# A change to a kernel

A Trainium2 kernel in raw Bass. Each change is traced through the code before it is run; then its result is given, and at the end why.

## The inputs

From the reference program:

~~~python
kernel_name = 'mk_adaln_d2_jaxref_r8_8c9f8e'
~~~

The reference program's inputs, by name, type and shape:

~~~text
L0_attn_x: float32 [8, 512, 128]
L0_attn_Wc_down: float32 [128, 64]
L0_attn_Wq_up: float32 [64, 128]
L0_attn_Wkv_up: float32 [64, 16]
L0_attn_Wc_proj: float32 [128, 128]
L0_ffn_Wr: float32 [128, 8]
L0_ffn_W1: float32 [8, 128, 512]
L0_ffn_b1: float32 [8, 512]
L0_ffn_W2: float32 [8, 512, 128]
L0_ffn_b2: float32 [8, 128]
L0_c: float32 [8, 128]
L0_wmod: float32 [128, 768]
L1_attn_W_qkv: float32 [128, 384]
L1_attn_ln_gamma: float32 [8]
L1_attn_ln_beta: float32 [8]
L1_attn_W_proj: float32 [128, 128]
L1_attn_b_proj: float32 [128]
L1_ffn_W_r: float32 [128, 128]
L1_ffn_W_k: float32 [128, 128]
L1_ffn_W_v: float32 [128, 128]
L1_ffn_mu_r: float32 [128]
L1_ffn_mu_k: float32 [128]
L1_c: float32 [8, 128]
L1_wmod: float32 [128, 768]
~~~

## The kernel

This version passes the check below. Parts that the changes do not touch are left out, as marked.

~~~python
from contextlib import ExitStack
import concourse.bass as bass
from concourse import mybir
F32 = mybir.dt.float32
BF16 = mybir.dt.bfloat16
I32 = mybir.dt.int32
ALU = mybir.AluOpType
ACT = mybir.ActivationFunctionType
AX_X = mybir.AxisListType.X
P = 128
NB, T, D = 8, 512, 128
NT = T // P
NTILE = NB * NT
NH, DH = 16, 8
LAT = 64
NE, DI = 8, 512
CAP = 1024
NC_DI = DI // P
NS = CAP // P
ROW = D + NE
EPS = 1e-5
BIG = 1.0e30
PARTS = 3
NPR = PARTS * PARTS * DH
KR = 96
KM = KR + PARTS
QB = 3
NSTEP = 10
STEPS = [(g, i) for g in range(NT) for i in range(g + 1)]
W1WIN = 64
DIGITS = 15
UNROLL = 5
NCH = 6
def max_groups():
    out = []
    for g in range(NT):
        per = 512 // (P * (g + 1))
        out += [(g, list(range(h, h + per))) for h in range(0, NH, per)]
    return out
GROUPS = max_groups()
NGRP = len(GROUPS)
HEAD_STEPS, BODY_STEPS = 1, 8
SLOTS = 4
def spread_groups():
    cost = [P * (g + 1) * len(hs) + 150 for g, hs in GROUPS]
    out = {(s, x): [] for s in range(NSTEP) for x in range(SLOTS)}
    n = (HEAD_STEPS + BODY_STEPS) * SLOTS
    acc = 0
    for k, c in enumerate(cost):
        s, x = divmod(min(int(acc / sum(cost) * n), n - 1), SLOTS)
        if s < HEAD_STEPS:
            out[NSTEP - HEAD_STEPS + s, x].append((2, k))
        else:
            out[s - HEAD_STEPS, x].append((1, k))
        acc += c
    return out
PLACES = spread_groups()
CHUNKS = [[k for x in range(SLOTS) for k in PLACES[s, x]] for s in range(NSTEP)]
class Shared:
    pass
class Misc:
    def __init__(self, order, banks):
        self.banks = banks
        self.index = {u: k for k, u in enumerate(order)}
    def __contains__(self, u):
        return u in self.index
    def bank(self, u):
        return self.index[u] % self.banks
    def full(self, u):
        return self.index[u] // self.banks + 1
MISC0 = {1: [("bc", -1)], 2: [("hT", 2)], 3: [("lat", 2)], 4: [("q", 2)], 5: [("k", 2)], 6: [("v", 2), ("h2", -2)],
         7: [("m", 1), ("lg", -2)], 8: [("pj", -1)]}
LEAD, TAIL = 2, 2
MIDDLE = 3
def misc_order(sched):
    return [(kind, n + o) for n in range(-LEAD, NB + TAIL) for s in range(NSTEP)
            for kind, o in sched.get(s, []) if 0 <= n + o < NB]
def build(nc, ins, out):
    ctx = ExitStack()
    with ctx:
        program(nc, ctx, ins, out)
def program(nc, ctx, ins, out, stop_after=None):
    def sb(name, shape, dt=F32):
        return ctx.enter_context(nc.sbuf_tensor(name, shape, dt))
    def sem(name):
        return ctx.enter_context(nc.semaphore(name))
    mid = ExitStack()
    a0 = ExitStack()
    def sbm(name, shape, dt=F32):
        return mid.enter_context(nc.sbuf_tensor(name, shape, dt))
    def sb0(name, shape, dt=F32):
        return a0.enter_context(nc.sbuf_tensor(name, shape, dt))
    def dram(name, shape, dt):
        return nc.dram_tensor(name, shape, dt, kind="Internal").ap()
    d_q = [dram(f"d_q{i}", [PARTS, DH, NH, T], BF16) for i in range(2)]
    d_k = [dram(f"d_k{i}", [PARTS, DH, T], BF16) for i in range(2)]
    d_m = [dram(f"d_m{i}", [PARTS, 64, P], BF16) for i in range(2)]
    d_y = [dram(f"d_y{i}", [4, DH + 1, 4, T], F32) for i in range(2)]
    d_r = [dram(f"d_r{i}", [NH, T], F32) for i in range(2)]
    d_tab = dram("d_tab", [NB * T, ROW], F32)
    d_acc = dram("d_acc", [NB * T, D], F32)
    bank = [a0.enter_context(nc.psum_tensor(f"bank{i}", [P, 512], F32)) for i in range(4)]
    ps_s = [a0.enter_context(nc.psum_tensor(f"ps_s{i}", [P, 1024], F32)) for i in range(2)]
    ps_mx, ps_y, ps_misc = bank[0:2], bank[2], bank[3]
    X = sb("X", [P, NTILE, D])
    ident = sb("ident", [P, P])
    identb = sb("identb", [P, P], BF16)
    maskT = sb("maskT", [P, P], BF16)
    neghalf = sb("neghalf", [P, NT])
    onehot = sb("onehot", [NB, NB, P])
    modT = sb("modT", [P, 2, NCH, NB])
    modR = sb("modR", [NB, 2, NCH * D])
    zrow = sb("zrow", [P, D])
    biti = sb("biti", [P, DIGITS, 3], I32)
    bitf = sb("bitf", [P, DIGITS])
    WT = sb("WT", [P, 3, D])
    GG = sb("GG", [P, NB, 3, D])
    WPG = sb("WPG", [P, NB, D])
    WVG = sb("WVG", [P, NB, D])
    BPG = sb("BPG", [P, NB, D])
    m1 = sb("m1", [P, 2])
    gmean = sb("gmean", [P, 2 * NH])
    w_qkv = sb("w_qkv", [P, 3 * D])
    w_proj = sb("w_proj", [P, D])
    b_proj = sb("b_proj", [P, D])
    w_cm = sb("w_cm", [P, 3, D])
    mu = sb("mu", [P, 2])
    gamma = sb("gamma", [P, 1])
    beta = sb("beta", [P, 1])
    SC = sbm("SC", [P, NE, NTILE])
    w1 = sbm("w1", [P, NE, DI])
    w2 = sbm("w2", [P, NE, NC_DI, D])
    b1T = sbm("b1T", [P, NE, NC_DI])
    cT = sb0("cT", [P, 2, NB])
    sT_e = sb0("sT_e", [P, 2, NB])
    siluT = sb0("siluT", [P, 2, NB])
    wmod = sb0("wmod", [P, 2, NCH * D])
    gtmp = sb0("gtmp", [NB, 2, 2, D])
    w_down = sb0("w_down", [P, LAT])
    w_q = sb0("w_q", [LAT, D])
    w_kv = sb0("w_kv", [LAT, 2 * DH])
    w_cp = sb0("w_cp", [P, D])
    w_r = sb0("w_r", [P, NE])
    Q = [sb0(f"Q{i}", [P, NH, T], BF16) for i in range(QB)]
    K = [sb0(f"K{i}", [P, T], BF16) for i in range(QB)]
    VE = [sb0(f"VE{i}", [P, NT, 32]) for i in range(QB)]
    PR = [sb0(f"PR{i}", [P, 4, 512]) for i in range(2)]
    MX = [sb0(f"MX{i}", [P, 64]) for i in range(2)]
    stat = sb0("stat", [P, NT, 6])
    mv = [sb0(f"mv{i}", [P, NT, 2]) for i in range(2)]
    ve = sb0("ve", [P, NT])
    rs = [sb0(f"rs{i}", [P, NT]) for i in range(2)]
    xn = sb0("xn", [P, NT, D])
    hT = sb0("hT", [P, T])
    latT = sb0("latT", [LAT, T])
    qs = sb0("qs", [P, PARTS, T], BF16)
    qr = sb0("qr", [P, T])
    ks = sb0("ks", [DH, PARTS, T], BF16)
    kr = sb0("kr", [DH, T])
    ms = sb0("ms", [64, PARTS, P], BF16)
    mr = sb0("mr", [64, P])
    ysb = [sb0(f"ysb{i}", [P, 512]) for i in range(2)]
    yt = sb0("yt", [P, T])
    lc = sb0("lc", [P, NH * T // P])
    rc = sb0("rc", [P, NH * T // P])
    rl = sb0("rl", [P, T])
    yn = sb0("yn", [P, T])
    wg = sb0("wg", [P, D])
    cbsb = [sb0(f"cbsb{i}", [P, 2, D]) for i in range(2)]
    stat2 = sb0("stat2", [P, NT, 6])
    mv2 = sb0("mv2", [P, NT, 2])
    ve2 = sb0("ve2", [P, NT])
    rs2 = sb0("rs2", [P, NT])
    xn2 = sb0("xn2", [P, NT, D])
    tab = sb0("tab", [P, NT, ROW])
    h2T = sb0("h2T", [P, T])
    lgm = sb0("lgm", [P, NT])
    lge = sb0("lge", [P, NT, NE])
    lgx = sb0("lgx", [P, NT, NE])
    lgs = sb0("lgs", [P, NT])
    lgr = sb0("lgr", [P, NT])
    s_x = [sem(f"x_loaded{b}") for b in range(NB)]
    s_w = sem("weights_loaded")
    s_lw = sem("late_weights_loaded")
    s_phase = sem("phase_done")
    s_cst, s_cst2 = sem("consts_cleared"), sem("consts_ready")
    s_mod_e, s_silu, s_modps, s_modR = sem("mod_exp"), sem("silu_ready"), sem("mod_ps_full"), sem("mod_rows_done")
    names = ["sT_full", "exp_done", "pv_done", "mx_full", "red_done", "misc_full", "misc_free",
             "mv_rdy", "rs_rdy", "xn_rdy", "q1_rdy", "q2_rdy", "q3_rdy", "k1_rdy", "k2_rdy", "k3_rdy",
             "m_rdy", "y_ev", "rc_rdy", "yn_rdy", "cb_rdy", "mv2_rdy", "rs2_rdy", "xn2_rdy", "h2_rdy", "lgx_rdy", "tab_rdy"]
    S = {n: sem("a0_" + n) for n in names}
    dnames = ["q_st0", "q_st1", "k_st0", "k_st1", "q_in0", "q_in1", "m_st", "m_in0", "m_in1", "y_st0", "y_st1",
              "yt_in", "lc_in", "r_st", "rl_in", "tab_st"]
    DS = {n: sem("a0_" + n) for n in dnames}
    s_act, s_dve, s_pool = sem("act_chain"), sem("dve_chain"), sem("pool_chain")
    weights = [
        (cT[:, 0, :], ins["L0_c"].rearrange("b d -> d b")), (cT[:, 1, :], ins["L1_c"].rearrange("b d -> d b")),
        (wmod[:, 0, :], ins["L0_wmod"]), (wmod[:, 1, :], ins["L1_wmod"]),
        (w_down[:, :], ins["L0_attn_Wc_down"]), (w_q[:, :], ins["L0_attn_Wq_up"]), (w_kv[:, :], ins["L0_attn_Wkv_up"]),
        (w_cp[:, :], ins["L0_attn_Wc_proj"]), (w_r[:, :], ins["L0_ffn_Wr"]),
    ]
    N_W = len(weights)
    def per_head(name):
        return bass.AP(ins[name].tensor, 0, [[0, NH], [1, DH], [1, 1]])
    late_weights = [
        (w_qkv[:, :], ins["L1_attn_W_qkv"]), (w_proj[:, :], ins["L1_attn_W_proj"]),
        (b_proj[:, :], bass.AP(ins["L1_attn_b_proj"].tensor, 0, [[0, P], [1, D]])),
        (w_cm[:, 0, :], ins["L1_ffn_W_r"]), (w_cm[:, 1, :], ins["L1_ffn_W_k"]), (w_cm[:, 2, :], ins["L1_ffn_W_v"]),
        (mu[:, 0:1], ins["L1_ffn_mu_r"].rearrange("(p o) -> p o", o=1)),
        (mu[:, 1:2], ins["L1_ffn_mu_k"].rearrange("(p o) -> p o", o=1)),
        (gamma[:, :], per_head("L1_attn_ln_gamma")), (beta[:, :], per_head("L1_attn_ln_beta")),
        (w1[:, :, :], ins["L0_ffn_W1"].rearrange("e d f -> d e f")),
        (b1T[:, :, :], ins["L0_ffn_b1"].rearrange("e (c p) -> p e c", p=P)),
    ] + [(w2[:, e, :, :], ins["L0_ffn_W2"][e].rearrange("(c p) d -> p c d", p=P)) for e in range(NE)]
    block = a0.enter_context(nc.Block())
    M0 = Misc(misc_order(MISC0), 1)
    chains = {}
    def link(eng, s, ins):
        chains[id(s)] = chains.get(id(s), 0) + 1
        ins.then_inc(s, 1)
        eng.wait_ge(s, chains[id(s)])
    def barrier(eng, k):
        eng.drain().then_inc(s_phase, 1)
        eng.wait_ge(s_phase, 5 * k)
    def bc(ap, shape):
        return ap.to_broadcast(shape)
    @block.tensor
    def _(pe):
        pe.wait_ge(s_w, 16 * N_W)
        pe.wait_ge(s_silu, 1)
        for l in range(2):
            for c in range(NCH):
                last = nc.tensor.matmul(ps_misc[:, (l * NCH + c) * NB:(l * NCH + c + 1) * NB],
                                        wmod[:, l, c * D:(c + 1) * D], siluT[:, l, :], start=True, stop=True)
        last.then_inc(s_modps, 1)
        for l in range(2):
            for h in range(2):
                last = nc.tensor.matmul(ps_s[l][0:NB, h * 512:h * 512 + 384], siluT[:, l, :],
                                        wmod[:, l, h * 384:(h + 1) * 384], start=True, stop=True)
        last.then_inc(s_modps, 1)
        barrier(pe, 1)
        def acquire(u):
            if M0.index[u] >= 1:
                pe.wait_ge(S["misc_free"], M0.index[u])
        def scores_T(b, s, half):
            g, i = STEPS[s]
            if b == 0 and s == 0 and half == 0:
                pe.wait_ge(s_modR, 2)
            if s == 0 and half == 0:
                pe.wait_ge(DS[f"m_in{b % 2}"], 48 * (b // 2 + 1))
            t2 = 2 * (NSTEP * b + s) + half
            if t2 >= 2:
                pe.wait_ge(S["exp_done"], t2 - 1)
            for hh in range(2):
                hg = 2 * half + hh
                last = nc.tensor.matmul(ps_s[half][:, 512 * hh:512 * hh + 512], K[b % QB][0:KM, P * i:P * i + P],
                                        Q[b % QB][0:KM, 4 * hg:4 * hg + 4, P * g:P * g + P],
                                        start=True, stop=(i < g))
            if i == g:
                for hh in range(2):
                    last = nc.tensor.matmul(ps_s[half][:, 512 * hh:512 * hh + 512], maskT[:, :],
                                            bc(identb[:, :].unsqueeze(1), [P, 4, P]), start=False, stop=True)
            last.then_inc(S["sT_full"], 1)
        def values(t, part):
            b, s = divmod(t, NSTEP)
            g, i = STEPS[s]
            if part == 1:
                return
            pe.wait_ge(S["exp_done"], 2 * t + 2)
            if s == 0:
                pe.wait_ge(S["misc_free"], M0.full(("v", b)))
            if i == 0 and NT * b + g >= 1:
                pe.wait_ge(S["y_ev"], NT * b + g)
            for j in range(4):
                last = nc.tensor.matmul(ps_y[32 * j:32 * j + 32, :], VE[b % QB][:, i, :], PR[t % 2][:, j, :],
                                        start=(i == 0), stop=(i == g), tile_position=(0, 32 * j))
            last.then_inc(S["pv_done"], 1)
        def maxima(n, groups):
            for o, k in groups:
                b = n + o
                if not 0 <= b < NB:
                    continue
                g, hs = GROUPS[k]
                G = NGRP * b + k
                w = P * (g + 1)
                if k == 0:
                    pe.wait_ge(DS[f"q_in{b % 2}"], 64 * (b // 2 + 1))
                if G >= 2:
                    pe.wait_ge(S["red_done"], G - 1)
                for x, h in enumerate(hs):
                    nc.tensor.matmul(ps_mx[G % 2][:, x * w:(x + 1) * w], Q[b % QB][0:KR, h, P * g:P * g + P],
                                     K[b % QB][0:KR, 0:w], start=(x == 0), stop=False, skip_group_check=True)
                diag = ps_mx[G % 2][:, 0:len(hs) * w].rearrange("p (x w) -> p x w", w=w)[:, :, w - P:w]
                nc.tensor.matmul(diag, identb[:, :], bc(maskT[:, :].unsqueeze(1), [P, len(hs), P]),
                                 start=False, stop=True, skip_group_check=True).then_inc(S["mx_full"], 1)
        def misc(kind, b):
            acquire((kind, b))
            m = ps_misc
            if kind == "hT":
                pe.wait_ge(S["xn_rdy"], b + 1)
                for i in range(NT):
                    last = nc.tensor.transpose(m[:, P * i:P * i + P], xn[:, i, :], ident[:, :])
            elif kind == "lat":
                last = nc.tensor.matmul(m[0:LAT, :], w_down[:, :], hT[:, :], start=True, stop=True)
            elif kind == "q":
                last = nc.tensor.matmul(m[:, :], w_q[:, :], latT[:, :], start=True, stop=True)
            elif kind == "k":
                last = nc.tensor.matmul(m[0:DH, :], w_kv[:, 0:DH], latT[:, :], start=True, stop=True)
            elif kind == "v":
                for i in range(NT):
                    last = nc.tensor.matmul(m[:, DH * i:DH * i + DH], latT[:, P * i:P * i + P], w_kv[:, DH:2 * DH],
                                            start=True, stop=True)
            elif kind == "m":
                pe.wait_ge(S["red_done"], NGRP * (b + 1))
                last = nc.tensor.transpose(m[0:64, 0:P], MX[b % 2][:, :], ident[:, :])
            elif kind == "bc":
                pe.wait_ge(s_modR, 2)
                last = nc.tensor.matmul(m[:, 0:384], onehot[:, b, :], modR[:, 0, 2 * D:5 * D], start=True, stop=True)
            elif kind == "pj":
                pe.wait_ge(S["yn_rdy"], b + 1)
                for i in range(NT):
                    last = nc.tensor.matmul(m[:, P * i:P * i + P], yn[:, P * i:P * i + P], wg[:, :],
                                            start=True, stop=True)
            elif kind == "h2":
                pe.wait_ge(S["h2_rdy"], b + 1)
                for i in range(NT):
                    last = nc.tensor.transpose(m[:, P * i:P * i + P], tab[:, i, 0:D], ident[:, :])
            elif kind == "lg":
                for i in range(NT):
                    last = nc.tensor.matmul(m[:, NE * i:NE * i + NE], h2T[:, P * i:P * i + P], w_r[:, :],
                                            start=True, stop=True)
            last.then_inc(S["misc_full"], 1)
        for n in range(-LEAD, NB + TAIL):
            for s in range(NSTEP):
                t = NSTEP * n + s - 1
                for x in range(SLOTS):
                    if x < 2 and 0 <= n < NB:
                        scores_T(n, s, x)
                    if x >= 2 and 0 <= t < NSTEP * NB:
                        values(t, x - 2)
                    maxima(n, PLACES[s, x])
                    if x == MIDDLE:
                        uses = [u for u in MISC0.get(s, []) if (u[0], n + u[1]) in M0]
                        for kind, o in uses[:1]:
                            misc(kind, n + o)
                for kind, o in uses[1:]:
                    misc(kind, n + o)
        barrier(pe, 2)
    @block.scalar
    def _(act):
        act.wait_ge(s_w, 16 * N_W)
        nc.scalar.activation(sT_e[:, :, :], cT[:, :, :], ACT.Exp, scale=-1.0).then_inc(s_mod_e, 1)
        barrier(act, 1)
        def full(u):
            act.wait_ge(S["misc_full"], M0.full(u))
        def misc(kind, b):
            m = ps_misc
            if kind == "hT":
                full((kind, b))
                nc.scalar.activation(hT[:, :], m[:, :], ACT.Identity, bias=modT[:, 0, 0, b:b + 1],
                                     scale=modT[:, 0, 1, b:b + 1]).then_inc(S["misc_free"], 1)
            elif kind == "lat":
                full((kind, b))
                nc.scalar.activation(latT[:, :], m[0:LAT, :], ACT.Copy).then_inc(S["misc_free"], 1)
            elif kind == "q":
                full((kind, b))
                if b >= 1:
                    act.wait_ge(DS[f"q_st{(b - 1) % 2}"], 16 * PARTS * ((b - 1) // 2 + 1))
                nc.scalar.activation(qs[:, 0, :], m[:, :], ACT.Copy).then_inc(S["q1_rdy"], 1)
            elif kind == "k":
                full((kind, b))
                if b >= 1:
                    act.wait_ge(DS[f"k_st{(b - 1) % 2}"], 16 * ((b - 1) // 2 + 1))
                nc.scalar.activation(ks[:, 0, :], m[0:DH, :], ACT.Copy).then_inc(S["k1_rdy"], 1)
            elif kind == "bc":
                full((kind, b))
                if b >= 2:
                    act.wait_ge(S["h2_rdy"], b - 1)
                nc.scalar.activation(cbsb[b % 2][:, :, :], m[:, D:3 * D].rearrange("p (a d) -> p a d", a=2),
                                     ACT.Copy).then_inc(S["cb_rdy"], 1)
            elif kind == "h2":
                full((kind, b))
                nc.scalar.activation(h2T[:, :], m[:, :], ACT.Copy).then_inc(S["misc_free"], 1)
        def y_out(Y):
            b, g = divmod(Y, NT)
            act.wait_ge(S["pv_done"], NSTEP * b + STEPS.index((g, g)) + 1)
            if Y >= 2:
                act.wait_ge(DS[f"y_st{Y % 2}"], 64 * (Y // 2))
            nc.scalar.activation(ysb[Y % 2][:, :], ps_y[:, :], ACT.Copy).then_inc(S["y_ev"], 1)
        for n in range(-LEAD, NB + TAIL):
            for s in range(NSTEP):
                t = NSTEP * n + s
                if 0 <= n < NB:
                    for half in range(2):
                        act.wait_ge(S["sT_full"], 2 * t + half + 1)
                        if t >= 2:
                            act.wait_ge(S["pv_done"], t - 1)
                        nc.scalar.activation(PR[t % 2][:, 2 * half:2 * half + 2, :],
                                             ps_s[half][:, :].rearrange("p (a f) -> p a f", a=2), ACT.Exp,
                                             scale=DH ** -0.5).then_inc(S["exp_done"], 1)
                if 0 <= t - 1 < NSTEP * NB:
                    b, ps = divmod(t - 1, NSTEP)
                    g, i = STEPS[ps]
                    if g == i:
                        y_out(NT * b + g)
                for kind, o in MISC0.get(s, []):
                    if (kind, n + o) in M0:
                        misc(kind, n + o)
                if s == 8 and 0 <= n - 2 < NB:
                    b = n - 2
                    act.wait_ge(S["misc_free"], M0.full(("lg", b)))
                    nc.scalar.activation(lgx[:, :, :], lge[:, :, :], ACT.Exp).then_inc(S["lgx_rdy"], 1)
        barrier(act, 2)
    @block.vector
    def _(dve):
        def lk(ins):
            link(dve, s_dve, ins)
        nc.vector.memset(neghalf[:, :], -0.5)
        nc.vector.memset(zrow[:, :], 0.0)
        for v in VE:
            nc.vector.memset(v[:, :, :], 0.0)
        lk(nc.vector.memset(K[0][:, :].bitcast(F32), 0.0))
        for k in K[1:]:
            lk(nc.vector.memset(k[:, :].bitcast(F32), 0.0))
        for v in VE:
            nc.vector.memset(v[:, :, DH:DH + 1], 1.0)
        for k in K:
            lk(nc.vector.memset(k[KR:KM, :], -1.0))
        dve.wait_ge(s_mod_e, 1)
        lk(nc.vector.tensor_scalar_add(sT_e[:, :, :], sT_e[:, :, :], 1.0))
        lk(nc.vector.reciprocal(siluT[:, :, :], sT_e[:, :, :]))
        nc.vector.tensor_tensor(siluT[:, :, :], siluT[:, :, :], cT[:, :, :], ALU.mult).then_inc(s_silu, 1)
        dve.wait_ge(s_modps, 1)
        lk(nc.vector.tensor_copy(modT[:, :, :, :].rearrange("p l c b -> p (l c b)"), ps_misc[:, 0:2 * NCH * NB]))
        for c in (1, 4):
            lk(nc.vector.tensor_scalar_add(modT[:, :, c, :], modT[:, :, c, :], 1.0))
        barrier(dve, 1)
        dve.wait_ge(s_modps, 2)
        for l in range(2):
            lk(nc.vector.tensor_copy(modR[:, l, :].rearrange("b (h f) -> b h f", h=2),
                                     ps_s[l][0:NB, :].rearrange("b (h f) -> b h f", h=2)[:, :, 0:384]))
        gates = modR[:, :, :].rearrange("b l (h r) -> b l h r", h=2)[:, :, :, 2 * D:3 * D]
        for l in range(2):
            lk(nc.vector.tensor_scalar(gtmp[:, l, :, :], gates[:, l, :, :], 0.0, 2.0, ALU.is_ge, ALU.mult))
            lk(nc.vector.scalar_tensor_tensor(gates[:, l, :, :], gtmp[:, l, :, :], -1.0, gates[:, l, :, :],
                                              ALU.add, ALU.mult))
            lk(nc.vector.tensor_scalar(gates[:, l, :, :], gates[:, l, :, :], 0.25, None, ALU.max))
            lk(nc.vector.scalar_tensor_tensor(gates[:, l, :, :], gtmp[:, l, :, :], -1.0, gates[:, l, :, :],
                                              ALU.add, ALU.mult))
            nc.vector.tensor_scalar_add(modR[:, l, 4 * D:5 * D], modR[:, l, 4 * D:5 * D], 1.0).then_inc(s_modR, 1)
        def full(u):
            dve.wait_ge(S["misc_full"], M0.full(u))
        def free(u):
            dve.wait_ge(S["misc_free"], M0.full(u))
        def norm_stats(src, st, m_, rdy):
            for i in range(NT):
                last = nc.vector.bn_stats(st[:, i, :], src[:, i, :])
            lk(last)
            for i in range(NT):
                last = nc.vector.bn_aggr(m_[:, i, :], st[:, i, :])
            last.then_inc(rdy, 1)
        def misc(kind, b):
            m = ps_misc
            if kind == "q":
                dve.wait_ge(S["q1_rdy"], b + 1)
                if b >= 1:
                    dve.wait_ge(S["q3_rdy"], b)
                nc.vector.tensor_tensor(qr[:, :], m[:, :], qs[:, 0, :], ALU.subtract).then_inc(S["misc_free"], 1)
                free((kind, b))
                nc.vector.tensor_copy(qs[:, 1, :], qr[:, :]).then_inc(S["q2_rdy"], 1)
            elif kind == "k":
                dve.wait_ge(S["k1_rdy"], b + 1)
                if b >= 1:
                    dve.wait_ge(S["k3_rdy"], b)
                nc.vector.tensor_tensor(kr[:, :], m[0:DH, :], ks[:, 0, :], ALU.subtract).then_inc(S["misc_free"], 1)
                free((kind, b))
                nc.vector.tensor_copy(ks[:, 1, :], kr[:, :]).then_inc(S["k2_rdy"], 1)
            elif kind == "v":
                full((kind, b))
                nc.vector.tensor_copy(VE[b % QB][:, :, 0:DH],
                                      m[:, 0:NT * DH].rearrange("p (i d) -> p i d", d=DH)).then_inc(S["misc_free"], 1)
            elif kind == "m":
                full((kind, b))
                if b >= 1:
                    dve.wait_ge(DS["m_st"], 16 * b)
                lk(nc.vector.tensor_copy(ms[:, 0, :], m[0:64, 0:P]))
                nc.vector.tensor_tensor(mr[:, :], m[0:64, 0:P], ms[:, 0, :], ALU.subtract).then_inc(S["misc_free"], 1)
                free((kind, b))
                lk(nc.vector.tensor_copy(ms[:, 1, :], mr[:, :]))
                nc.vector.tensor_tensor(ms[:, 2, :], mr[:, :], ms[:, 1, :], ALU.subtract).then_inc(S["m_rdy"], 1)
            elif kind == "bc":
                dve.wait_ge(S["cb_rdy"], b + 1)
                nc.vector.tensor_tensor(wg[:, :], m[:, 0:D], w_cp[:, :], ALU.mult).then_inc(S["misc_free"], 1)
            elif kind == "pj":
                full((kind, b))
                nc.vector.tensor_tensor(X[:, NT * b:NT * b + NT, :], X[:, NT * b:NT * b + NT, :],
                                        m[:, :].rearrange("p (i d) -> p i d", i=NT), ALU.add).then_inc(S["misc_free"], 1)
            elif kind == "lg":
                full((kind, b))
                lg = m[:, 0:NT * NE].rearrange("p (i e) -> p i e", i=NT)
                lk(nc.vector.tensor_reduce(lgm[:, :], lg, AX_X, ALU.max))
                if b >= 1:
                    dve.wait_ge(S["lgx_rdy"], b)
                nc.vector.tensor_tensor(lge[:, :, :], lg, bc(lgm[:, :].unsqueeze(2), [P, NT, NE]),
                                        ALU.subtract).then_inc(S["misc_free"], 1)
        for n in range(-LEAD, NB + TAIL):
            for s in range(NSTEP):
                for o, k in CHUNKS[s]:
                    b = n + o
                    if 0 <= b < NB:
                        g, hs = GROUPS[k]
                        G = NGRP * b + k
                        w = P * (g + 1)
                        dve.wait_ge(S["mx_full"], G + 1)
                        if k == 0 and b >= 2:
                            dve.wait_ge(S["misc_full"], M0.full(("m", b - 2)))
                        c = NH * g + hs[0]
                        nc.vector.tensor_reduce(MX[b % 2][:, c:c + len(hs)],
                                                ps_mx[G % 2][:, 0:len(hs) * w].rearrange("p (x w) -> p x w", w=w),
                                                AX_X, ALU.max).then_inc(S["red_done"], 1)
                b = n + 2
                if 0 <= b < NB and s == 0:
                    dve.wait_ge(s_x[b], 16)
                    norm_stats(X[:, NT * b:NT * b + NT, :], stat, mv[b % 2], S["mv_rdy"])
                b = n - 2
                if 0 <= b < NB and s == 0:
                    dve.wait_ge(S["misc_free"], M0.full(("pj", b)))
                    if b >= 1:
                        dve.wait_ge(S["xn2_rdy"], b)
                    norm_stats(X[:, NT * b:NT * b + NT, :], stat2, mv2, S["mv2_rdy"])
                b = n - 1
                if 0 <= b < NB and s == 3:
                    dve.wait_ge(DS["lc_in"], 16 * (b + 1))
                    if b >= 1:
                        dve.wait_ge(DS["r_st"], 16 * b)
                    nc.vector.reciprocal(rc[:, :], lc[:, :]).then_inc(S["rc_rdy"], 1)
                for kind, o in MISC0.get(s, []):
                    if (kind, n + o) in M0:
                        misc(kind, n + o)
                b = n - 2
                if 0 <= b < NB and s == 9:
                    dve.wait_ge(S["lgx_rdy"], b + 1)
                    lk(nc.vector.tensor_reduce(lgs[:, :], lgx[:, :, :], AX_X, ALU.add))
                    lk(nc.vector.reciprocal(lgr[:, :], lgs[:, :]))
                    if b >= 1:
                        dve.wait_ge(DS["tab_st"], 16 * b)
# ... lines 547 to 553 left out
        def lk(ins):
            link(pool, s_pool, ins)
# ... lines 556 to 570 left out
        def norm_apply(dst, src, m_, r_, rdy):
            for i in range(NT):
                last = nc.gpsimd.tensor_scalar(dst[:, i, :], src[:, i, :], m_[:, i, 0:1], r_[:, i:i + 1],
                                               ALU.subtract, ALU.mult)
            last.then_inc(rdy, 1)
# ... lines 576 to 632 left out
        def y_store(Y):
            b, g = divmod(Y, NT)
            sp.wait_ge(S["y_ev"], Y + 1)
            if g == 0 and b >= 2:
                sp.wait_ge(DS["yt_in"], 64 * (b - 1))
                sp.wait_ge(DS["lc_in"], 16 * (b - 1))
            for j in range(4):
                sp.dma_start(d_y[b % 2][j][:, :, P * g:P * g + P],
                             ysb[Y % 2][32 * j:32 * j + DH + 1, :].rearrange("p (h q) -> p h q", q=P)
                             ).then_inc(DS[f"y_st{Y % 2}"], 16)
# ... lines 643 to 760 left out
def moe(nc, ctx, g):
    ph = ExitStack()
    def sb(name, shape, dt=F32):
        return ph.enter_context(nc.sbuf_tensor(name, shape, dt))
    def sem(name):
        return ctx.enter_context(nc.semaphore(name))
    def bc(ap, shape):
        return ap.to_broadcast(shape)
    NG = P // NE
    ST = sb("ST", [P, 2 * P])
# ... lines 771 to 785 left out
    TH = sb("TH", [P, NE])
# ... lines 787 to 801 left out
    A = sb("A", [P, NE, NTILE, 2 * NS], BF16)
    R = [sb(f"R{i}", [P, NTILE, P], BF16) for i in range(2)]
# ... lines 804 to 807 left out
    XG = [sb(f"XG{i}", [P, NS, ROW]) for i in range(3)]
    XT = [sb(f"XT{i}", [P, CAP]) for i in range(2)]
    H = [sb(f"H{i}", [P, NC_DI, 512]) for i in range(2)]
    yb = sb("yb", [P, 512])
    Y = [sb(f"Y{i}", [P, NS, D]) for i in range(2)]
    ps_x = [ph.enter_context(nc.psum_tensor(f"ps_x{i}", [P, 512], F32)) for i in range(2)]
    ps_h = [ph.enter_context(nc.psum_tensor(f"ps_h{i}", [P, 512], F32)) for i in range(2)]
    ps_o = [ph.enter_context(nc.psum_tensor(f"ps_o{i}", [P, 512], F32)) for i in range(2)]
    ps_l = ph.enter_context(nc.psum_tensor("ps_l", [P, 512], F32))
    ps_r = ph.enter_context(nc.psum_tensor("ps_r", [P, 512], F32))
# ... lines 818 to 829 left out
    def link(eng, s, ins):
        g.chains[id(s)] = g.chains.get(id(s), 0) + 1
        ins.then_inc(s, 1)
        eng.wait_ge(s, g.chains[id(s)])
    def barrier(eng, k):
        eng.drain().then_inc(g.s_phase, 1)
        eng.wait_ge(g.s_phase, 5 * k)
# ... lines 837 to 839 left out
        def lk(ins):
            link(pool, s_pool, ins)
# ... lines 842 to 858 left out
        def gathers(e):
            pool.wait_ge(idx_rdy, e + 1)
            if e >= 3:
                pool.wait_ge(x_ps, 2 * (e - 2))
                pool.wait_ge(y_rdy, 2 * (e - 2))
            for k in range(NS):
                nc.gpsimd.indirect_dma_start(out=XG[e % 3][:, k, :], out_offset=None, in_=g.d_tab,
                                             in_offset=bass.IndirectOffsetOnAxis(ap=idx[:, e, k:k + 1], axis=0)
                                             ).then_inc(gat[e % 3][k // 4], 16)
        def scatters(e):
            if e >= 1:
                pool.wait_ge(scat, 16 * NS * e)
            for k in range(NS):
                if k % 4 == 0:
                    pool.wait_ge(y_rdy, 2 * e + k // 4 + 1)
                nc.gpsimd.indirect_dma_start(out=g.d_acc, out_offset=bass.IndirectOffsetOnAxis(ap=idx[:, e, k:k + 1], axis=0),
                                             in_=Y[e % 2][:, k, :], in_offset=None,
                                             compute_op=ALU.add).then_inc(scat, 16)
# ... lines 877 to 885 left out
    def _(dve):
        def lk(ins):
            link(dve, s_dve, ins)
        V = nc.vector
# ... lines 890 to 928 left out
        def ranks(dst, ps):
            lk(V.tensor_copy(tot[:, :, :], ps[:, 256:512].rearrange("p (e t) -> p e t", t=NTILE)))
            lk(V.tensor_tensor_scan(run[:, :, :].rearrange("p e t -> p (e t)"),
                                    onesv[:, :, :].rearrange("p e t -> p (e t)"),
                                    tot[:, :, :].rearrange("p e t -> p (e t)"), 0.0, ALU.mult, ALU.add))
            lk(V.tensor_tensor(run[:, :, :], run[:, :, :], tot[:, :, :], ALU.subtract))
            lk(V.tensor_tensor(dst[:, :, :], run[:, :, :], ps[:, 0:256].rearrange("p (e t) -> p e t", t=NTILE), ALU.add))
# ... lines 936 to 951 left out
        def tile_onehot(e):
            wide = [P, NTILE, NS]
            lk(V.tensor_tensor(ohA[:, :, :], bc(stilef[:, e, :].unsqueeze(2), wide), bc(kval[:, :].unsqueeze(1), wide),
                               ALU.is_equal))
            V.tensor_tensor(A[:, e, :, 0:NS], ohA[:, :, :], bc(iota[:, 0:NTILE].unsqueeze(2), wide), ALU.mult)
            lk(V.tensor_scalar(A[:, e, :, NS:2 * NS], ohA[:, :, :], iota_p[:, 0:1], None, ALU.mult))
        def onehot(e):
            tile_onehot(e)
            if e >= 2:
                dve.wait_ge(l_ps, e - 1)
            V.tensor_tensor(R[e % 2][:, :, :], bc(iota[:, :].unsqueeze(1), [P, NTILE, P]),
                            bc(slotf[:, e, :].unsqueeze(2), [P, NTILE, P]), ALU.is_equal).then_inc(R_rdy, 1)
        def index(e):
            dve.wait_ge(l_ps, e + 1)
            lk(V.tensor_copy(lst[:, :], ps_l[:, 0:2 * NS]))
            nc.vector.scalar_tensor_tensor(lstf[:, :], lst[:, 0:NS], float(P), lst[:, NS:2 * NS], ALU.mult,
                                           ALU.add).then_inc(l_free, 1)
            dve.wait_ge(l_free, e + 1)
            V.tensor_copy(idx[:, e, :], lstf[:, :]).then_inc(idx_rdy, 1)
# ... lines 971 to 999 left out
    def _(pe):
        T_ = nc.tensor
# ... lines 1002 to 1031 left out
        def lists(e):
            pe.wait_ge(R_rdy, e + 1)
            if e == 0:
                pe.wait_ge(wT_cp, 1)
            if e >= 1:
                pe.wait_ge(l_free, e)
            for t in range(NTILE):
                last = T_.matmul(ps_l[:, 0:2 * NS], R[e % 2][:, t, :], A[:, e, t, :], start=(t == 0), stop=(t == NTILE - 1))
            last.then_inc(l_ps, 1)
        def rows_T(e):
            for h in range(2):
                pe.wait_ge(gat[e % 3][h], 16 * 4 * (e // 3 + 1))
                if e >= 1:
                    pe.wait_ge(x_cp, 2 * e - 1 + h)
                for k in range(4):
                    last = T_.transpose(ps_x[h][:, P * k:P * k + P], XG[e % 3][:, 4 * h + k, 0:D], g.ident[:, :])
                last.then_inc(x_ps, 1)
        def first(e):
            for h in range(2):
                pe.wait_ge(x_cp, 2 * e + h + 1)
                for c in range(NC_DI):
                    u = NC_DI * (2 * e + h) + c
                    if u >= 2:
                        pe.wait_ge(h_cp, u - 1)
                    T_.matmul(ps_h[u % 2][:, :], g.w1[:, e, P * c:P * c + P], XT[e % 2][:, 512 * h:512 * h + 512],
                              start=True, stop=True).then_inc(h_ps, 1)
        def second(e):
            for h in range(2):
                pe.wait_ge(h_cp, NC_DI * (2 * e + h + 1))
                if e >= 1:
                    pe.wait_ge(o_cp, 2 * e - 1 + h)
                else:
                    pe.wait_ge(gg_cp, NB)
                for k in range(4):
                    for c in range(NC_DI):
                        last = T_.matmul(ps_o[h][:, P * k:P * k + P], H[h][:, c, P * k:P * k + P], g.w2[:, e, c, :],
                                         start=(c == 0), stop=(c == NC_DI - 1))
                last.then_inc(o_ps, 1)
# ... lines 1070 to 1106 left out
    def _(sp):
        sp.dma_start(B2[:, :, :].rearrange("p e d -> p (e d)"), bass.AP(g.ins["L0_ffn_b2"].tensor, 0, [[0, P], [1, NE * D]])
                     ).then_inc(b2_in, 16)
        barrier(sp, 3)
# ... lines 1111 to 1114 left out
NU = 2 * NT
HU = NH // 2
DV = DH + 1
EARLY = 1
RSQRT_MAGIC = float(0x5F3759DF)
def block1(nc, ctx, g, out, dump=False):
    if dump:
        sd = ctx.enter_context(nc.semaphore("dumped"))
        with nc.Block() as block:
            @block.sync
            def _(sp):
                sp.dma_start(out.rearrange("b t d -> (b t) d"), g.d_acc).then_inc(sd, 16)
                sp.wait_ge(sd, 16)
        return
    ph = ExitStack()
    def sb(name, shape, dt=F32):
        return ph.enter_context(nc.sbuf_tensor(name, shape, dt))
    def sem(name):
        return ctx.enter_context(nc.semaphore(name))
    def bc(ap, shape):
        return ap.to_broadcast(shape)
# ... lines 1136 to 1138 left out
    KB = [sb(f"KB{i}", [P, NH, T]) for i in range(2)]
    QT = [sb(f"QT{i}", [P, T]) for i in range(2)]
    KT = sb("KT", [P, T])
    VF = [sb(f"VF{i}", [P, NT * HU * 2 * 2 * DV + 32]) for i in range(3)]
    VB = [v[:, 0:NT * HU * 2 * 2 * DV].rearrange("p (i a w x) -> p i a w x", i=NT, a=HU, w=2) for v in VF]
    yrow = [sb(f"yrow{i}", [P, 2 * P]) for i in range(2)]
    AC = sb("AC", [P, NT, D])
# ... lines 1146 to 1152 left out
    QK = [sb(f"QK{i}", [P, NT, 2 * D]) for i in range(2)]
# ... lines 1154 to 1157 left out
    QKN = sb("QKN", [P, NT, 2 * D])
    mxs = [sb(f"mxs{i}", [P, HU]) for i in range(2)]
    SU = [sb(f"SU{i}", [P, 512]) for i in range(2)]
    PB = [sb(f"PB{i}", [P, 512]) for i in range(2)]
    PT = [sb(f"PT{i}", [P, 512]) for i in range(2)]
    rcp = sb("rcp", [P, 2, NH])
    YN = sb("YN", [P, NT, D])
# ... lines 1165 to 1170 left out
    GT = sb("GT", [P, T + 1])
    t1 = sb("t1", [P, 2, T])
    xm = sb("xm", [P, 2, T])
    KA = sb("KA", [P, T])
    KA2 = sb("KA2", [P, T])
    RT = sb("RT", [P, T])
    OU = sb("OU", [P, NT, D])
    ps = [ph.enter_context(nc.psum_tensor(f"b1ps{i}", [P, 512], F32)) for i in range(8)]
# ... lines 1179 to 1183 left out
    S = {n: sem("b1_" + n) for n in names}
# ... lines 1185 to 1189 left out
    M = Misc(order, 3)
    def link(eng, s, ins):
        g.chains[id(s)] = g.chains.get(id(s), 0) + 1
        ins.then_inc(s, 1)
        eng.wait_ge(s, g.chains[id(s)])
    def barrier(eng, k):
        eng.drain().then_inc(g.s_phase, 1)
        eng.wait_ge(g.s_phase, 5 * k)
    def m_of(u):
        return ps_m[M.bank(u)]
    def full(eng, u):
        eng.wait_ge(S[f"misc_full{M.bank(u)}"], M.full(u))
    def free(u):
        return S[f"misc_free{M.bank(u)}"]
    def evacuated(eng, u):
        eng.wait_ge(free(u), M.full(u))
    def newton(eng, lk):
        v_, y_, w_ = var[:, :, :], rq[:, :, :], nwt[:, :, :]
        for step in range(3):
            lk(eng.tensor_tensor(w_, v_, y_, ALU.mult))
            lk(eng.tensor_tensor(w_, w_, y_, ALU.mult))
            lk(eng.tensor_scalar(w_, w_, -0.5, 1.5, ALU.mult, ALU.add))
            last = eng.tensor_tensor(y_, y_, w_, ALU.mult)
            if step < 2:
                lk(last)
        last.then_inc(S["rq"], 1)
    block = ph.enter_context(nc.Block())
    @block.tensor
    def _(pe):
        T_ = nc.tensor
        def misc(kind, b):
            u = (kind, b)
            m = m_of(u)
            if M.full(u) >= 2:
                pe.wait_ge(free(u), M.full(u) - 1)
            if kind == "hT":
                pe.wait_ge(S["xn"], b + 1)
                for i in range(NT):
                    last = T_.transpose(m[:, P * i:P * i + P], xn[:, i, :], ident[:, :])
            elif kind[:2] == "qk":
                i = int(kind[2])
                evacuated(pe, ("hT", b))
                T_.matmul(m[:, 0:2 * D], hT[:, P * i:P * i + P], wqk, start=True, stop=True)
                for w in range(2):
                    for h2 in range(2):
                        last = T_.matmul(m[64 * h2:64 * h2 + 64, 2 * D + 64 * w:2 * D + 64 * w + 64],
                                         hT[:, P * i + 64 * w:P * i + 64 * w + 64],
                                         g.w_qkv[:, 2 * D:3 * D].rearrange("c (a b d) -> c b a d", b=2, d=DH)[:, h2],
                                         start=True, stop=True, tile_position=(0, 64 * h2), skip_group_check=True)
            elif kind == "kT" or kind == "qT":
                pe.wait_ge(S["qkn"], b + 1)
                o = D if kind == "kT" else 0
                for i in range(NT):
                    last = T_.transpose(m[:, P * i:P * i + P], QKN[:, i, o:o + D], ident[:, :])
            elif kind == "yT":
                pe.wait_ge(S["yn"], NT * (b + 1))
                for i in range(NT):
                    last = T_.transpose(m[:, P * i:P * i + P], YN[:, i, :], ident[:, :])
            elif kind == "pj":
                evacuated(pe, ("yT", b))
                for i in range(NT):
                    last = T_.matmul(m[:, P * i:P * i + P], yT[:, P * i:P * i + P], WPG[:, b, :], start=True, stop=True)
            elif kind == "gT":
                pe.wait_ge(S["xn2"], b + 1)
                for i in range(NT):
                    last = T_.transpose(m[:, P * i:P * i + P], xn2[:, i, :], ident[:, :])
            elif kind == "ck":
                pe.wait_ge(S["xm"], b + 1)
                last = T_.matmul(m[:, :], WT[:, 1, :], xm[:, 1, :], start=True, stop=True)
            elif kind == "cr":
                for i in range(NT):
                    last = T_.matmul(m[:, P * i:P * i + P], xm[:, 0, P * i:P * i + P], WT[:, 0, :], start=True, stop=True)
            elif kind == "kv":
                pe.wait_ge(S["ka2"], b + 1)
                for i in range(NT):
                    last = T_.matmul(m[:, P * i:P * i + P], KA2[:, P * i:P * i + P], WVG[:, b, :], start=True, stop=True)
            last.then_inc(S[f"misc_full{M.bank(u)}"], 1)
# ... lines 1267 to 1280 left out
        def transposes(U):
            pe.wait_ge(S["exp"], U + 1)
            if U >= 1:
                pe.wait_ge(S["pt"], U)
            for k in range(HU // 2):
                last = T_.transpose(ps_t[:, P * k:P * k + P], PB[U % 2][:, P * k:P * k + P], ident[:, :])
            last.then_inc(S["t_ps"], 1)
# ... lines 1288 to 1301 left out
        def rows_T(tile):
            pe.wait_ge(S["yrow"], tile + 1)
            if tile >= 1:
                pe.wait_ge(S["yn"], tile)
            for hh in range(2):
                last = T_.transpose(ps_n[:, P * hh:P * hh + P], yrow[tile % 2][:, P * hh:P * hh + P], ident[:, :])
            last.then_inc(S["n_ps"], 1)
        for n in range(-LEAD1, NB + TAIL1):
            for u in range(NU):
                U = NU * n + u
# ... lines 1312 to 1323 left out
    def _(act):
        A_ = nc.scalar
# ... lines 1326 to 1328 left out
        def misc(kind, b):
            u = (kind, b)
            m = m_of(u)
            if kind == "hT":
                full(act, u)
                A_.activation(hT[:, :], m[:, :], ACT.Identity, bias=modT[:, 1, 0, b:b + 1],
                              scale=modT[:, 1, 1, b:b + 1]).then_inc(free(u), 1)
            elif kind[:2] == "qk":
                i = int(kind[2])
                t = NT * b + i
                full(act, u)
                if t >= 2:
                    act.wait_ge(S["var"], t - 1)
                A_.activation(sq[t % 2][:, :], m[:, 0:2 * D], ACT.Square).then_inc(S["sq"], 1)
                if i == 0 and b >= 2:
                    act.wait_ge(S["qkn"], b - 1)
                A_.activation(QK[b % 2][:, i, :], m[:, 0:2 * D], ACT.Copy).then_inc(S["qk_cp"], 1)
                if b >= 3:
                    act.wait_ge(S["v_ps"], NU * (b - 3) + 2 * i + 2)
                if b < 3 and i == 0:
                    act.wait_ge(S["vz"], b + 1)
                mv4 = m[:, 2 * D:3 * D].rearrange("p (w a d) -> p a w d", w=2, d=DH)
                A_.activation(VB[b % 3][0:64, i, :, :, 0:DH], mv4[0:64], ACT.Copy)
                A_.activation(VB[b % 3][64:P, i, :, :, DV:DV + DH], mv4[64:P], ACT.Copy).then_inc(free(u), 1)
            elif kind == "kT":
                full(act, u)
                if b >= 1:
                    act.wait_ge(k_in[(b - 1) % 2], 16 * NH * ((b - 1) // 2 + 1))
                A_.activation(KT[:, :], m[:, :], ACT.Identity, bias=g.beta[:, 0:1], scale=g.gamma[:, 0:1]
                              ).then_inc(free(u), 1)
            elif kind == "qT":
                full(act, u)
                if b >= 2:
                    act.wait_ge(S["s_ps"], NU * (b - 1))
                A_.activation(QT[b % 2][:, :], m[:, :], ACT.Identity, bias=g.beta[:, 0:1], scale=g.gamma[:, 0:1]
                              ).then_inc(free(u), 1)
            elif kind == "yT":
                full(act, u)
                A_.activation(yT[:, :], m[:, :], ACT.Copy).then_inc(free(u), 1)
            elif kind == "gT":
                full(act, u)
                if b >= 1:
                    act.wait_ge(S["xm"], b)
                A_.activation(GT[:, 1:T + 1], m[:, :], ACT.Identity, bias=modT[:, 1, 3, b:b + 1],
                              scale=modT[:, 1, 4, b:b + 1]).then_inc(free(u), 1)
                evacuated(act, u)
                A_.activation(t1[:, 0, :], GT[:, 1:T + 1], ACT.Copy, scale=g.mu[:, 0:1])
                A_.activation(t1[:, 1, :], GT[:, 1:T + 1], ACT.Copy, scale=g.mu[:, 1:2]).then_inc(S["t1"], 1)
            elif kind == "ck":
                full(act, u)
                if b >= 1:
                    act.wait_ge(S["ka2"], b)
                A_.activation(KA[:, :], m[:, :], ACT.Relu).then_inc(free(u), 1)
            elif kind == "cr":
                full(act, u)
                if b >= 1:
                    evacuated(act, ("kv", b - 1))
                A_.activation(RT[:, :], m[:, :], ACT.Tanh, scale=0.5).then_inc(free(u), 1)
        for n in range(-LEAD1, NB + TAIL1):
            for u in range(NU):
                U = NU * n + u
# ... lines 1390 to 1409 left out
    def _(dve):
        V = nc.vector
        def lk(ins):
            link(dve, s_dve, ins)
# ... lines 1414 to 1418 left out
        def norm_stats(src, st, m_, rdy):
            for i in range(NT):
                last = V.bn_stats(st[:, i, :], src[:, i, :])
            lk(last)
            for i in range(NT):
                last = V.bn_aggr(m_[:, i, :], st[:, i, :])
            last.then_inc(rdy, 1)
        def misc(kind, b):
            u = (kind, b)
            m = m_of(u)
            if kind[:2] == "qk":
                i = int(kind[2])
                t = NT * b + i
                dve.wait_ge(S["sq"], t + 1)
                if i == 0 and b >= 1:
                    dve.wait_ge(S["rq"], b)
                V.tensor_reduce(var[:, i, :], sq[t % 2][:, :].rearrange("p (h d) -> p h d", d=DH), AX_X,
                                ALU.add).then_inc(S["var"], 1)
            elif kind == "pj":
                full(dve, u)
                dve.wait_ge(S["bp"], b + 1)
                Xb = X[:, NT * b:NT * b + NT, :]
                V.tensor_tensor(Xb, Xb, m[:, :].rearrange("p (i d) -> p i d", i=NT), ALU.add).then_inc(free(u), 1)
                evacuated(dve, u)
                norm_stats(Xb, stat2, mv2, S["mv2"])
            elif kind == "kv":
                full(dve, u)
                evacuated(dve, ("cr", b))
                if b >= 1:
                    dve.wait_ge(S["xo"], b)
                V.scalar_tensor_tensor(OU[:, :, :].rearrange("p i d -> p (i d)"), RT[:, :], 1.0, m[:, :], ALU.add,
                                       ALU.mult).then_inc(free(u), 1)
        for n in range(-LEAD1, NB + TAIL1):
            for u in range(NU):
                U = NU * n + u
# ... lines 1454 to 1480 left out
                W = U - 2
# ... lines 1482 to 1523 left out
    def _(pool):
        G = nc.gpsimd
        def lk(ins):
            link(pool, s_pool, ins)
        def norm_apply(dst, src, m_, r_, rdy):
            for i in range(NT):
                last = G.tensor_scalar(dst[:, i, :], src[:, i, :], m_[:, i, 0:1], r_[:, i:i + 1],
                                       ALU.subtract, ALU.mult)
            last.then_inc(rdy, 1)
        def rstd(ve_, m_, dst, rdy):
            lk(G.tensor_scalar(ve_[:, :], m_[:, :, 1], EPS, None, ALU.add))
            G.tensor_tensor(dst[:, :], ve_[:, :], g.neghalf[:, :], ALU.pow).then_inc(rdy, 1)
# ... lines 1536 to 1608 left out
_INS = ["L0_attn_x", "L0_attn_Wc_down", "L0_attn_Wq_up", "L0_attn_Wkv_up", "L0_attn_Wc_proj", "L0_ffn_Wr", "L0_ffn_W1",
# ... lines 1610 to 1612 left out
def kernel(**inputs):
# ... lines 1614 to 1618 left out
    for name in _INS:
        a = np.ascontiguousarray(inputs[name])
        arrays[name] = a
        aps[name] = nc.dram_tensor(name, a.shape, mybir.dt.from_np(a.dtype), kind="ExternalInput").ap()
    out = nc.dram_tensor("y", (NB, T, D), F32, kind="ExternalOutput").ap()
# ... lines 1624 to 1627 left out
~~~

## The check

Each version is built for the chip and then run in the instruction-level simulator with its race detector on. The run must end, and the outputs must be finite and agree with the reference within bounds. A version can fail by a data race, a semaphore race, a deadlock, NaN or inf, wrong values, a read of memory that it has not written, or a refusal by the build. The simulator fills memory that was never written with NaN and refuses most reads of bytes that still belong to an earlier tile.

## Change 1, to the kernel above

~~~diff
--- before.py
+++ after.py
@@ -71,7 +71,7 @@
 MISC0 = {1: [("bc", -1)], 2: [("hT", 2)], 3: [("lat", 2)], 4: [("q", 2)], 5: [("k", 2)], 6: [("v", 2), ("h2", -2)],
          7: [("m", 1), ("lg", -2)], 8: [("pj", -1)]}
 LEAD, TAIL = 2, 2
-MIDDLE = 3
+MIDDLE = 1
 def misc_order(sched):
     return [(kind, n + o) for n in range(-LEAD, NB + TAIL) for s in range(NSTEP)
             for kind, o in sched.get(s, []) if 0 <= n + o < NB]
@@ -341,9 +341,10 @@
                     maxima(n, PLACES[s, x])
                     if x == MIDDLE:
                         uses = [u for u in MISC0.get(s, []) if (u[0], n + u[1]) in M0]
-                        for kind, o in uses[:1]:
+                        early = 1 if uses and uses[0][0] != "m" else 0
+                        for kind, o in uses[:early]:
                             misc(kind, n + o)
-                for kind, o in uses[1:]:
+                for kind, o in uses[early:]:
                     misc(kind, n + o)
         barrier(pe, 2)
     @block.scalar
~~~

### Trace

1. Hunk 1 sets `MIDDLE` from 3 to 1, so PE issues the first misc use of a step after slot 1's scores and maxima, ahead of `values` and the slot 2 and 3 maxima. Hunk 2 adds `early`, which is 0 when `uses` is empty or its first kind is "m", else 1. The rest is issued after the slot loop. Touched: issue positions of matmuls into `ps_misc` (bank[3]), with `misc_full`, `misc_free`, `red_done`. No shape, size or operand changes.

2. Is `early` always defined, and does every use appear once? `x == MIDDLE` is met at x=1 of each step. `uses[:early]` and `uses[early:]` partition the list in order. Trips: n=-2, s=2 gives [hT], early 1. n=0, s=7 gives [("m",1)], early 0. n=3, s=7 gives [m, lg], early 0, both in order afterwards. n=7, s=7 gives [lg], since m would be batch 8, so early 1. `misc_order` still matches the PE order, so `M0.index` and `M0.full` counts hold.

3. Would "m" block PE at x=1? It waits `red_done >= NGRP*(b+1)`. Groups number 4+8+16+16 = 44. `spread_groups` covers 36 slots; the last group's start lies under one slot from the end, so it falls in slot 35, giving s=7, x=3 with offset 1. At n=-1, m(0) needs 44 reductions, the last fed by a matmul at x=3. The exception issues "m" after x=3, and DVE runs `CHUNKS[7]` before its misc. Closed by `uses[0][0] != "m"`.

4. Can another early use wait for work behind it in the same step? `acquire` waits `misc_free >= M0.index[u]`, meaning the previous use was freed. For a step's first use, that previous use belongs to an earlier step. Middle trip: lat(b) at s=3 needs hT(b) freed by ACT in step 2. ACT there may first wait for scores of step 2 and earlier `values`, all already issued on PE.

5. Kind-specific waits: bc needs `s_modR` 2, made once before DVE's loop. hT needs `xn_rdy`, fed by statistics at s=0; it runs at s=2. pj(b) at n=b+1, s=8 needs `yn_rdy`. The last values of b issue at n=b+1, s=0, and DVE's reciprocal is at s=3. h2(b) alone at n=6 or later depends on `mv2_rdy` from s=0 and on bc(b) of the previous n. The Pool and SP loops between these are left out, so their exact placement cannot be checked. No printed dependency on same-step slots 2 or 3 appears. y_out comes at ACT steps 1, 3, 6 and 0, while pj sits at 8.

6. Does the maxima pipeline now stall? Slots 2 and 3 wait `red_done >= G-1`, from DVE's chunk loop, which precedes DVE misc of that step. DVE's earlier step misc needs PE misc from step s-1, already issued. No cycle.

7. `values` waits `exp_done >= 2*t+2`, from ACT's previous step, and `y_ev` for a tile whose y_out also lies in an earlier ACT step. At s=0 it waits for v(b), issued at n=b-2, s=6. ACT cannot be stuck at a misc behind these, since earlier misc uses are all issued.

8. Did any consumer use `misc_full` as proof of older PE reads that now come later? v(b) lets DVE overwrite `VE[b % QB]`. The last reader is values of b-3, issued at n=b-2, s=0, x=2, ahead of step 6. The Trainium skill says matmuls complete in program order, so `full(("v", b))` covers it. `MX[b % 2]` is reused after m(b-2), whose own transpose is the reader. wg is rewritten at bc(b+1), after pj(b). latT and hT are rewritten only after later misc uses that follow their readers.

9. PSUM banks: `ps_misc` is separate from `ps_y`, `ps_mx` and `ps_s`. Each ps_misc matmul still sits behind `acquire`. The copy and subtraction of q run in turn through `q1_rdy`. Moving it ahead of `values` mixes no accumulation group, because ps_y holds its own bank while its `start=False` matmuls continue.

10. Semaphores: `misc_free` rises once per use, by ACT or DVE, and the next use cannot begin before that rise, so counts stay ordered. `misc_full` has PE as sole incrementer.

11. Weighing: the riskiest move was "m" against its own last maxima, closed by the exception; next are the pj and h2 waits through unseen Pool and SP loops, whose printed inputs all come from earlier steps. The forecast is a pass, with the remaining doubt in those unseen loops.

Verdict before the run: it passes the check (chance of passing: 92 in 100).

### Result

The version passed the check.

## Why change 1 passed

A near version deadlocked:

~~~text
DeadlockException: Deadlock detected!
simulate(): machine quiescent with 34 timeline(s) still parked — deadlock:
  core 0 I-252: parked on SemWait { wait: SyncWait { sync_type: semaphore, id: 121, ant_name: Some("a0_red_done"), wait_mode: sem_ge_imm, wait_value: Some(44), wait_reg: None }, receive_overhead_ns: 29 }
  core 0 I-2694: parked on SemWait { wait: SyncWait { sync_type: semaphore, id: 117, ant_name: Some("a0_sT_full"), wait_mode: sem_ge_imm, wait_value: Some(1), wait_reg: None }, receive_overhead_ns: 8 }
[cut]
~~~

From that version to this one:

~~~diff
--- before.py
+++ after.py
@@ -342,7 +342,8 @@
                     if x == MIDDLE:
                         uses = [u for u in MISC0.get(s, []) if (u[0], n + u[1]) in M0]
-                        for kind, o in uses[:1]:
+                        early = 1 if uses and uses[0][0] != "m" else 0
+                        for kind, o in uses[:early]:
                             misc(kind, n + o)
-                for kind, o in uses[1:]:
+                for kind, o in uses[early:]:
                     misc(kind, n + o)
         barrier(pe, 2)
~~~

The dangerous move is `("m", b)`: its wait `pe.wait_ge(S["red_done"], NGRP * (b + 1))` sits on PE, the engine that feeds those reductions.

`GROUPS` has 4+8+16+16 = 44 entries, with costs summing to 27080. Group 43 starts at 26418, which scales to 35.12 of 36 slots. It lands in `PLACES[7, 3]` with offset 1; group 42 lands in `PLACES[7, 2]`. For m(0) both are issued at n=-1, s=7, in slots 2 and 3.

The near version issued m(0) after slot 1. PE waited there for `red_done` 44, while the `mx_full` increments for groups 42 and 43 stood behind it in its own stream. The message shows that wait at value 44, and another parked on `sT_full` 1, for scores that PE never reached.

`early = 1 if uses and uses[0][0] != "m" else 0` leaves "m" to `uses[early:]`, after all four slots. Every other early use but the first, hT(0), whose `acquire` does not wait, waits through `acquire` for a release fed by an earlier step, and the printed kind-specific inputs also come from earlier steps.

The deciding rule comes from the code, with the message confirming it: a PE wait must not need work that PE issues later. The passing kernel had `MIDDLE = 3`, and `maxima(n, PLACES[s, x])` precedes the misc call there, so its wait was already fed.

On a chip. No chip run of this version is shown, and a pass in the simulator leaves that open.

The trace in hindsight. The forecast was right. Step 3 decided it: 44 reductions, the last group in s=7, x=3, and "m" issued after the slots. The near version's message confirms the value 44.

Step 9 is false in "Each ps_misc matmul still sits behind `acquire`": the 12 setup matmuls into `ps_misc` have no `acquire` and precede `barrier(pe, 1)`. The change does not touch them.

Step 5 left the Pool and SP loops open, and step 11 kept that doubt. The passing run settles that they cause no deadlock in the simulator. The other recounted numbers hold.

To carry over. When a PE operation is moved earlier among the slots of a step, compute which slot issues the last matmul that its semaphore wait depends on, and check each kind of operation separately.
